# A change to a kernel

A Trainium2 kernel in Tile. Each change is traced through the code before it is run; then its result is given, and at the end why.

## The inputs

From the reference program:

~~~python
kernel_name = 'mk_conv_preact_d4_conv_nchw192_7a8d68'
~~~

The reference program's inputs, by name, type and shape:

~~~text
x: float32 [16, 192, 32, 32]
L0_conv_ln_w: float32 [192]
L0_conv_ln_b: float32 [192]
L0_conv_w_up: float32 [192, 768]
L0_conv_b_up: float32 [768]
L0_conv_conv_k: float32 [384, 4]
L0_conv_conv_b: float32 [384]
L0_conv_w_q: float32 [384, 384]
L0_conv_w_k: float32 [384, 384]
L0_conv_w_i: float32 [1152, 12]
L0_conv_b_i: float32 [12]
L0_conv_w_f: float32 [1152, 12]
L0_conv_b_f: float32 [12]
L0_conv_skip: float32 [384]
L0_conv_mh_w: float32 [384]
L0_conv_mh_b: float32 [384]
L0_conv_w_down: float32 [384, 192]
L0_conv_b_down: float32 [192]
L0_conv_w_lin: float32 [192, 192]
L0_conv_b_lin: float32 [192]
L0_conv_conv2_w: float32 [192, 192, 3, 3]
L0_conv_conv2_b: float32 [192]
L0_conv_bn_g: float32 [192]
L0_conv_bn_b: float32 [192]
L1_conv_preproj_w: float32 [6, 32]
L1_conv_preproj_b: float32 [6]
L1_conv_enc_w: float32 [2, 6, 3]
L1_conv_q_w: float32 [2, 6, 3]
L1_conv_k_w: float32 [2, 6, 3]
L1_conv_q_proj_w: float32 [4, 6]
L1_conv_q_proj_b: float32 [4]
L1_conv_k_proj_w: float32 [4, 6]
L1_conv_k_proj_b: float32 [4]
L1_conv_ln_gamma: float32 [4]
L1_conv_ln_beta: float32 [4]
L1_conv_raw_tau: float32 []
L1_conv_attn_gate: float32 []
L2_conv_w_off: float32 [18, 192, 3, 3]
L2_conv_b_off: float32 [18]
L2_conv_w_def: float32 [192, 1, 3, 3]
L3_conv_w_in: float32 [510, 192, 1, 1]
L3_conv_w_dw: float32 [1020, 1, 3, 3]
L3_conv_fft_w: float32 [510, 1, 1, 2, 2]
L3_conv_w_out: float32 [192, 510, 1, 1]
~~~

## The kernel

This version passes the check below. Parts that the changes do not touch are left out, as marked.

~~~python
import math
from contextlib import ExitStack
from types import SimpleNamespace
import numpy as np
import concourse.bass as bass
import concourse.tile as tile
from concourse import mybir
F32 = mybir.dt.float32
I32 = mybir.dt.int32
AF = mybir.ActivationFunctionType
ALU = mybir.AluOpType
AX = mybir.AxisListType
PSUM = bass.MemoryType.PSUM
ACT = {mybir.EngineType.Activation}
DRAM = bass.MemoryType.DRAM
HW = 1024
HS = 512
def groupstats(nc, pool, mm, cn, x):
    st = pool.tile([96, 2, 2, 6], F32, tag="gnst", name="gnst")
    mv = pool.tile([96, 2, 2], F32, tag="gnmv", name="gnmv")
    for k in range(2):
        for h in range(2):
            nc.vector.bn_stats(st[:, k, h, :], x[k][:, h * HS:(h + 1) * HS])
        nc.vector.bn_aggr(mv[:, k, :], st[:, k, :, :].rearrange("p a b -> p (a b)"))
    yield 1.5
    pg = mm("pgn")
    nc.tensor.matmul(pg[:96, 0:2], cn.g6, mv[:, :, 0], start=True, stop=True)
    yield 1.0
    gm = pool.tile([96, 2], F32, tag="gngm", name="gngm")
    nc.vector.tensor_copy(gm, pg[:96, 0:2])
    dd = pool.tile([96, 2], F32, tag="gndd", name="gndd")
# ... lines 32 to 35 left out
    pv = mm("pgv")
    nc.tensor.matmul(pv[:96, 0:2], cn.g6, dd, start=True, stop=True)
    yield 1.5
    rs = pool.tile([96, 2], F32, tag="gnrs", name="gnrs")
# ... lines 40 to 42 left out
def groupnorm(nc, pool, mm, cn, x, out):
    gm, rs = yield from groupstats(nc, pool, mm, cn, x)
    nm = pool.tile([96, 2], F32, tag="gnnm", name="gnnm")
    nc.vector.scalar_tensor_tensor(nm, gm, -1.0, rs, ALU.mult, ALU.mult)
    yield 1.5
    for k in range(2):
        xk = x[k] if len(out[k].shape) == 2 else x[k].rearrange("p (r w) -> p r w", w=32)
        nc.scalar.activation(out[k], xk, AF.Identity, bias=nm[:, k:k + 1], scale=rs[:, k:k + 1])
V96 = {"bn_g": 0, "bn_b": 1}
V192 = {"ln_w": 0, "ln_b": 1, "b_lin": 2, "b_down": 3, "conv2_b": 4}
V128 = {"b_up": 0, "conv_k": 6, "conv_b": 18, "skip": 21, "mh_w": 24, "mh_b": 27}
def const_cols(nc, pool, cn, vals):
    t = pool.tile([128, len(vals)], F32, name="constcols")
    for j, (name, v) in enumerate(vals):
        nc.vector.memset(t[:, j:j + 1], v)
        setattr(cn, name, t[:, j:j + 1])
def load(nc, pool, ap, name, eng=None):
    t = pool.tile(list(ap.shape), F32, name=name)
    (eng or nc.sync).dma_start(t, ap)
    return t
def weave(streams):
    streams = [[s[2] if len(s) > 2 else 0.0, s[1], s[0]] for s in streams]
    while streams:
        s = min(streams, key=lambda s: s[0])
        try:
            s[0] += next(s[2]) / s[1]
        except StopIteration:
            streams.remove(s)
def phase_a(tc, d, ydram, stats, cn, nb):
    nc = tc.nc
    with ExitStack() as ctx:
        wp = ctx.enter_context(tc.tile_pool(name="a_w", bufs=1))
        pp = ctx.enter_context(tc.tile_pool(name="a_ps", bufs=3, space=PSUM))
        slots = {"pconv": ("cv", 1), "pdown": ("dz", 1), "pz": ("dz", 1)}
        slots.update({n: ("ch", 2) for n in ("pvt", "pkt", "pinter", "pdc", "pintra", "ph")})
        def mm(name):
            tag, bufs = slots.get(name, ("mm", 2))
            return pp.tile([128, 512], F32, tag=tag, name=name, bufs=bufs)
        se = pp.tile([128, 2, 2, 256], F32, tag="se", name="se", bufs=1)
        dp = ctx.enter_context(tc.tile_pool(name="a_d", bufs=1, space=DRAM))
        gd = dp.tile([2 * nb, 4, 12, 128], F32, name="gd")
        qp = ctx.enter_context(tc.tile_pool(name="a_q", bufs=1))
        sctx = ctx.enter_context(ExitStack())
        sp = sctx.enter_context(tc.tile_pool(name="a_s", bufs=1))
# ... lines 87 to 89 left out
        wq = wp.tile([128, 3, 384], F32, name="wq")
        nc.sync.dma_start(wq, d["w_q"].rearrange("(k p) n -> p k n", p=128))
        wk = wp.tile([128, 3, 384], F32, name="wk")
        nc.sync.dma_start(wk, d["w_k"].rearrange("(k p) n -> p k n", p=128))
        wqk = sp.tile([128, 6, 44], F32, name="wqk")
        nc.sync.dma_start(wqk, d["w_if"][0:768].rearrange("(k p) n -> p k n", p=128))
        wif = wp.tile([128, 3, 44], F32, name="wif")
        nc.sync.dma_start(wif, d["w_if"][768:1152].rearrange("(k p) n -> p k n", p=128))
        bif = load(nc, wp, d["b_if"], "bif")
        wdown = wp.tile([128, 3, 256], F32, name="wdown")
        nc.sync.dma_start(wdown, d["w_down"].rearrange("(k p) n -> p k n", p=128))
        wlin = load(nc, wp, d["w_lin"], "wlin")
        wc2 = wp.tile([128, 5, 4, 192], F32, name="wc2")
# ... lines 103 to 108 left out
        ones1 = wp.tile([12, 128], F32, name="ones1")
        nc.vector.memset(ones1, 1.0)
        ones2 = wp.tile([128, 2, 128], F32, name="ones2")
        nc.vector.memset(ones2[:, 0, :], 1.0 / 192.0)
        nc.vector.memset(ones2[:, 1, :], 1.0 / 384.0)
        def c192(n):
            return v192[:, :, V192[n]]
        def c128(n, j):
            o = V128[n] + j
            return v128[:, o:o + 1]
        bup = wp.tile([128, 6], F32, name="bup")
# ... lines 120 to 125 left out
        wup2 = wp.tile([128, 2, 768], F32, name="wup2")
        for k in range(2):
            nc.vector.tensor_scalar_mul(wup2[:, k, :], wup[:, k, :], c192("ln_w")[:, k:k + 1])
        wqT = sp.tile([128, 3, 384], F32, name="wqT")
        nc.sync.dma_start(wqT, d["w_qT"].rearrange("(k p) n -> p k n", p=128))
        wkT = sp.tile([128, 3, 384], F32, name="wkT")
        nc.sync.dma_start(wkT, d["w_kT"].rearrange("(k p) n -> p k n", p=128))
        wg = wp.tile([128, 3, 44], F32, name="wg")
        for m in range(3):
            pb = mm("pwg")
            for k in range(6):
                src = wqT if k < 3 else wkT
                nc.tensor.matmul(pb[:, 0:44], src[:, k % 3, m * 128:(m + 1) * 128], wqk[:, k, :],
                                 start=(k == 0), stop=(k == 5))
            nc.vector.tensor_copy(wg[:, m, :], pb[:, 0:44])
        states = circuits(nc, d, cn, sp, qp)
        sctx.close()
        w0, w1, w2, w3 = (wc2[:, :, j, :] for j in range(4))
# ... lines 144 to 148 left out
        p1 = ctx.enter_context(tc.tile_pool(name="a_1", bufs=1))
        p2 = ctx.enter_context(tc.tile_pool(name="a_2", bufs=2))
        def t512(name):
            return p2.tile([128, HS], F32, tag="t512", name=name, bufs=4)
        v33_ = []
        for i in range(2):
            t = p1.tile([128, 12, 33], F32, name=f"v33{i}")
            nc.vector.memset(t[:, :, 32:33], 1.0)
            v33_.append(t)
        w12 = p1.tile([76, 512], F32, name="w12")
        nc.vector.memset(w12, 0.0)
        qbd = p1.tile([128, 3, 2, 128], F32, name="qbd")
        nc.gpsimd.memset(qbd, 0.0)
        yraw_ = [p1.tile([128, 2, 16, 34], F32, name=f"yraw{i}") for i in range(2)]
        for t in yraw_:
            nc.gpsimd.memset(t, 0.0)
        yt = p1.tile([128, 4, 2, 34, 16], F32, name="yt")
        nc.gpsimd.memset(yt, 0.0)
        bn0 = p1.tile([128, nb, 2, 6], F32, name="bn0")
        bn1 = p1.tile([128, nb, 6], F32, name="bn1")
        cst = p1.tile([128, 3, 132], F32, name="cst")
        SC = 32.0 ** -0.5
        tables = "natural_log_exp_and_others"
        nc.scalar.preload_act_table_set(tables)
        def silu(*aps):
            with tc.manual_schedule(engines=ACT):
                nc.scalar.preload_act_table_set("silu_and_others")
                for ap in aps:
                    nc.scalar.activation(ap, ap, AF.Silu)
                nc.scalar.preload_act_table_set(tables)
        xs = [None] * nb
        prev = SimpleNamespace(xin=None, mc=None)
        def norm192(x):
            st = p2.tile([128, 2, 2, 6], F32, tag="gnst", name="gnst")
            mv = p2.tile([128, 2, 2], F32, tag="gnmv", name="gnmv")
# ... lines 184 to 187 left out
            def groups(name, v):
                p = mm(name)
                for k in range(2):
                    for j, r in ((0, 128), (1, 64)):
                        nc.tensor.matmul(p[:, k:k + 1], g192[:r, j, k, :], v[:r, j:j + 1],
                                         start=(j == 0), stop=(j == 1))
                return p[:, 0:2]
            gm = p2.tile([128, 2], F32, tag="gngm", name="gngm")
            nc.vector.tensor_copy(gm, groups("pgn", mv[:, :, 0]))
            dd = p2.tile([128, 2], F32, tag="gndd", name="gndd")
# ... lines 198 to 200 left out
            rs = p2.tile([128, 2], F32, tag="gnrs", name="gnrs")
# ... lines 202 to 206 left out
        def both(name, w, c0, x):
            p = [mm(name) for _ in range(2)]
            for i in range(2):
                nc.tensor.matmul(p[i], w[:, 0, c0 + i * 128:c0 + (i + 1) * 128], x[:, 0, :], start=True, stop=False)
            for i in range(2):
                r = slice(i * 64, i * 64 + 64)
                nc.tensor.matmul(p[i], w[r, 1, c0 + i * 128:c0 + (i + 1) * 128], x[r, 1, :], start=False, stop=True)
            return p
        def one(name, w, c0, x):
            p = mm(name)
            for k, r in ((0, 128), (1, 64)):
                nc.tensor.matmul(p, w[:r, k, c0:c0 + 128], x[:r, k, :], start=(k == 0), stop=(k == 1))
            return p
        def front(n, o):
            b, hf = n // 2, n % 2
            if hf == 0:
                x = p1.tile([128, 2, HW], F32, tag="x", name="x")
# ... lines 224 to 234 left out
            hn = p2.tile([128, 2, HS], F32, tag="hn", name="hn")
# ... lines 236 to 243 left out
            nc.scalar.activation(rs, rs, AF.Exp, scale=-0.5)
            nc.vector.tensor_mul(hn, hn, rs.unsqueeze(1).to_broadcast([128, 2, HS]))
            yield 9.0
            xin = p2.tile([128, 3, 3 + HS], F32, tag="xin", name="xin")
# ... lines 248 to 252 left out
            xa = p2.tile([128, 3, HS], F32, tag="xa", name="xa")
# ... lines 254 to 265 left out
            lin = p2.tile([128, 2, HS], F32, tag="lin", name="lin")
# ... lines 267 to 275 left out
            gt = p1.tile([44, HS], F32, tag="gt", name="gt")
# ... lines 277 to 279 left out
            gi = p1.tile([12, HS], F32, tag="gi", name="gi")
            nc.vector.tensor_copy(gi, gt[32:44, :])
            gf = gt[0:12, :]
            lf = p1.tile([12, HS], F32, tag="lf", name="lf")
# ... lines 284 to 287 left out
            m_ = p1.tile([12, 1 + HS], F32, tag="m", name="m")
# ... lines 289 to 293 left out
            mc = p2.tile([12, 1], F32, tag="mc", name="mc")
# ... lines 295 to 306 left out
            wt = p1.tile([12, 4, 128], F32, tag="lf", name="wt")
# ... lines 308 to 311 left out
            mch = p1.tile([12, 4], F32, tag="mch", name="mch")
            nc.vector.tensor_copy(mch, w1t[:, :, 0])
            nc.vector.tensor_tensor(w1t, gch, mch.unsqueeze(2).to_broadcast([12, 4, 128]), ALU.add)
            fc = p1.tile([12, 4], F32, tag="fc", name="fc")
# ... lines 316 to 318 left out
            qT = p2.tile([128, 3, HS], F32, tag="qT", name="qT")
            kT = p2.tile([128, 3, HS], F32, tag="kT", name="kT")
            for ct in range(3):
# ... lines 322 to 333 left out
                if ct == 1:
# ... lines 335 to 337 left out
                    wtm = p2.tile([128, 4, 76], F32, tag="wtm", name="wtm")
# ... lines 339 to 343 left out
                    fcb = p2.tile([128, 3, 4], F32, tag="fcb", name="fcb")
# ... lines 345 to 350 left out
        def quotients(c, num, ho):
            cs = slice(c * 128, (c + 1) * 128)
            den = p2.tile([128, 12], F32, tag="den", name="den")
# ... lines 354 to 356 left out
            mu = p2.tile([128, 12], F32, tag="mu", name="mu")
            nc.vector.tensor_reduce(mu, num[:, :, 0:32], AX.X, ALU.add)
            nc.vector.tensor_scalar_mul(mu, mu, 1.0 / 32.0)
            hc = p2.tile([128, 12, 32], F32, tag="hc", name="hc")
# ... lines 361 to 365 left out
            vr = p2.tile([128, 12], F32, tag="vr", name="vr")
# ... lines 367 to 404 left out
        def chunks(n, o):
# ... lines 406 to 409 left out
            for c in range(4):
                cs = slice(c * 128, (c + 1) * 128)
                v33 = v33_[c % 2]
                dm = p2.tile([128, 12, 128], F32, tag="dm", name="dm")
# ... lines 414 to 424 left out
                kw = p1.tile([128, 12, 32], F32, tag="kw", name="kw")
# ... lines 426 to 434 left out
                num = p2.tile([128, 12, 33], F32, tag="num", name="num")
# ... lines 436 to 440 left out
                if not (hf == 1 and c == 3):
# ... lines 442 to 447 left out
                    dc = p1.tile([128, 3, 132], F32, tag="dc", name="dc")
# ... lines 449 to 454 left out
                for ct in range(3):
# ... lines 456 to 462 left out
                    pt = p2.tile([128, 512], F32, tag="pt", name="pt")
# ... lines 464 to 475 left out
                if c == 1:
                    sz = p1.tile([128, 3, HS], F32, tag="sz", name="sz")
# ... lines 478 to 530 left out
        def fronts():
            for n in range(2 * nb):
                yield from front(n, os_[n])
        def recurrences():
            for n in range(2 * nb):
                yield from chunks(n, os_[n])
            yield 3.0
            yield from late.todo
        def convolutions():
            for b in range(nb):
                yield from conv(b)
# ... lines 542 to 546 left out
RV = {"preproj_b": (0, 6), "gamma": (6, 4), "beta": (10, 4), "raw_tau": (14, 1), "gate": (15, 1), "ang": (16, 108)}
def angle_sin(nc, pool, out, v, n, name):
    vi = pool.tile([64, n], I32, name=name + "_i")
    vf = pool.tile([64, n], F32, name=name + "_f")
    nc.vector.tensor_copy(vi, v)
    nc.vector.tensor_copy(vf, vi)
    r = pool.tile([64, n], F32, name=name + "_r")
# ... lines 554 to 561 left out
def circuits(nc, d, cn, p1, p2):
    coef = p2.tile([64, 6, 36], F32, name="q_coef")
    gp, gq, gr, gu, nq, nr = (coef[:, i, :] for i in range(6))
    def gates():
        ang = p1.tile([64, 108], F32, name="ang")
        o, n = RV["ang"]
        nc.sync.dma_start(ang, d["rowvec"][0:1, o:o + n].partition_broadcast(64).rearrange("q o n -> q (o n)"))
        s = p1.tile([64, 108], F32, name="q_s")
        c = p1.tile([64, 108], F32, name="q_c")
        v = p1.tile([64, 108], F32, name="q_v")
        nc.vector.tensor_scalar_mul(v, ang, 0.25 / math.pi)
        angle_sin(nc, p1, s, v, 108, "qs")
        v2 = p1.tile([64, 108], F32, name="q_v2")
# ... lines 575 to 580 left out
        def prod(a, b_, name):
            t = p1.tile([64, 36], F32, name=name)
            nc.vector.tensor_mul(t, a, b_)
            return t
# ... lines 585 to 602 left out
    def fresh(tag="q_st"):
        return p2.tile([64, 3, 64], F32, tag=tag, name="qst", bufs=2)
    def gate(st, i, g):
        hi, lo = 1 << i, 32 >> i
        sc_ = slice(g, g + 1)
        def half(x, b_, comp):
            w = x.rearrange("p c (h b l) -> p (c h) b l", h=hi, b=2)
            return w[:, comp * hi:(comp + 2) * hi, b_, :]
        new = fresh()
        tmp = p2.tile([64, 2, 64], F32, tag="q_tmp", name="qtmp", bufs=1)
# ... lines 613 to 625 left out
    def cnot(st, i, j):
        new = fresh()
        if j == i + 1:
            def part(x, c_, t_):
                return x.rearrange("p k (h c t l) -> p (k h) c t l", h=1 << i, c=2, t=2)[:, :, c_, t_, :]
            def keep(x):
                return x.rearrange("p k (h c m) -> p (k h) c m", h=1 << i, c=2)[:, :, 0, :]
        else:
            def part(x, c_, t_):
                return x.rearrange("p k (t m c) -> p k t m c", t=2, c=2)[:, :, t_, :, c_]
            def keep(x):
                return x.rearrange("p k (m c) -> p (k m) c", c=2)[:, :, 0]
        nc.vector.tensor_copy(keep(new), keep(st))
        nc.vector.tensor_copy(part(new, 1, 0), part(st, 1, 1))
        nc.vector.tensor_copy(part(new, 1, 1), part(st, 1, 0))
        return new
    def pqc(st, which):
        for dpt in range(2):
            for i in range(6):
                st = gate(st, i, which * 12 + dpt * 6 + i)
                yield 1.0
            for i in range(6):
                st = cnot(st, i, (i + 1) % 6)
                if i % 2:
                    yield 0.5
        return st
    def states():
        st = fresh()
        nc.vector.memset(st, 0.0)
        nc.vector.tensor_copy(st[:, 1, :], cn.ident[0:64, 0:64])
        enc = yield from pqc(st, 0)
        ekeep = p2.tile([64, 3, 64], F32, name="q_enc")
        nc.vector.tensor_copy(ekeep, enc)
        for w in range(2):
            st = yield from pqc(ekeep, 1 + w)
            for r in range(2):
                nc.vector.tensor_copy(cn.lqk[r * 64:r * 64 + 64, w, :], st[:, 1:3, :].rearrange("p c l -> p (c l)"))
            yield 1.0
    gates()
    return states()
def phase_b(tc, d, out, ydram, stats, cn, nb):
    nc = tc.nc
    with ExitStack() as ctx:
        wp = ctx.enter_context(tc.tile_pool(name="b_w", bufs=1))
        p1 = ctx.enter_context(tc.tile_pool(name="b_1", bufs=1))
        p2 = ctx.enter_context(tc.tile_pool(name="b_2", bufs=2))
        dp = ctx.enter_context(tc.tile_pool(name="b_d", bufs=1, space=DRAM))
        pp = ctx.enter_context(tc.tile_pool(name="b_ps", bufs=2, space=PSUM))
        def big(name):
            return pp.tile([128, 1024], F32, tag="big", name=name, bufs=2)
        def mm(name):
            return pp.tile([128, 512], F32, tag="mm", name=name, bufs=2)
        def ps(tag):
            return pp.tile([128, 512], F32, tag=tag, name=tag, bufs=1)
        def sb(tag, bufs, n=HW):
            return lambda name: p2.tile([128, n], F32, tag=tag, name=name, bufs=bufs)
        v4, e4, u4 = sb("v4", 5), sb("e4", 3), sb("u4", 3)
        u8 = sb("u8", 2, 2048)
        psit, xp, u384 = sb("psit", 2, HS), sb("xp", 3, HS), sb("u384", 2, 384)
        def pairs(name):
            return p2.tile([128, 2, 192], F32, tag="acc", name=name, bufs=5)
        def xtile(name):
            return p2.tile([96, 2, HW], F32, tag="x", name=name, bufs=2)
        v96 = load(nc, wp, d["v96"], "v96b")
        preproj = load(nc, wp, d["preproj"], "preproj")
        rv = wp.tile([128, 16], F32, name="rv")
        nc.sync.dma_start(rv, d["rowvec"][0:1, 0:16].partition_broadcast(128).rearrange("q o n -> q (o n)"))
        def row(n):
            o, m = RV[n]
            return rv[:, o:o + m]
        zsgn = load(nc, wp, d["zsgn"], "zsgn")
        projT = load(nc, wp, d["projT"], "projT")
        woff = wp.tile([96, 2, 9, 32], F32, name="woff")
        nc.sync.dma_start(woff, d["w_off"].rearrange("(k p) t n -> p k t n", p=96))
        wdef = wp.tile([128, 9, 192], F32, name="wdef")
        nc.sync.dma_start(wdef.rearrange("p t c -> p (t c)"),
                          d["w_def"].partition_broadcast(128).rearrange("q o n -> q (o n)"))
        gridb = wp.tile([128, 8, 18], F32, name="gridb")
        nc.sync.dma_start(gridb.rearrange("p t c -> p (t c)"), d["grid"])
        boff = wp.tile([128, 18], F32, name="boff")
        nc.sync.dma_start(boff, d["b_off"].partition_broadcast(128).rearrange("q n o -> q (n o)"))
        nc.vector.tensor_tensor(gridb, gridb, boff.unsqueeze(1).to_broadcast([128, 8, 18]), ALU.add)
        wdw = wp.tile([128, 24, 4], F32, name="wdw")
        nc.sync.dma_start(wdw[:, :, 0:3], d["w_dw"].rearrange("p (n x) -> p n x", x=3))
# ... lines 710 to 714 left out
        wout = wp.tile([128, 2, 2, 192], F32, name="wout")
        nc.sync.dma_start(wout, d["w_out"])
        win = wp.tile([96, 2, 512], F32, name="win")
        nc.sync.dma_start(win, d["w_in"].rearrange("(k p) a n -> p k (a n)", p=96))
        fft = wp.tile([128, 4, 2, 2], F32, name="fft")
# ... lines 720 to 722 left out
        for w in range(2):
            nc.tensor.matmul(pa[:, w * 4:w * 4 + 4], zsgn, projT[:, w, :], start=True, stop=True)
        amat = wp.tile([128, 2, 52], F32, name="amat")
        nc.vector.memset(amat, 0.0)
        nc.vector.tensor_copy(amat[:, :, 20:24], pa[:, 0:8].rearrange("p (a b) -> p a b", a=2))
        projb = load(nc, wp, d["projb"], "projb")
        tw = wp.tile([128, 8], F32, name="tauw")
# ... lines 730 to 742 left out
        rtau = wp.tile([128, 2], F32, name="rtau")
        nc.vector.reciprocal(rtau[:, 0:1], tw[:, 3:4])
        nc.vector.tensor_scalar_mul(rtau[:, 1:2], rtau[:, 0:1], -1.0)
        nc.vector.tensor_scalar_mul(rtau[:, 0:1], rtau[:, 0:1], 2.0)
        bnst = v4("bnst")[:96, 0:2 * nb * 12].rearrange("p (k b h s) -> p k b h s", k=2, b=nb, h=2)
        nc.sync.dma_start(bnst, stats.rearrange("(k p) b h s -> p k b h s", p=96))
        bn = wp.tile([96, 2, 2], F32, name="bnmv")
        bsc = wp.tile([96, 2], F32, name="bnsc")
        bsh = wp.tile([96, 2], F32, name="bnsh")
        for k in range(2):
            nc.vector.bn_aggr(bn[:, k, :], bnst[:, k, :, :, :].rearrange("p b h s -> p (b h s)"))
        nc.scalar.activation(bsc, bn[:, :, 1], AF.Ln, bias=cn.eps5[:96])
        nc.scalar.activation(bsc, bsc, AF.Exp, scale=-0.5)
        nc.vector.tensor_mul(bsc, bsc, v96[:, :, V96["bn_g"]])
        nc.vector.tensor_mul(bsh, bn[:, :, 0], bsc)
        nc.vector.tensor_sub(bsh, v96[:, :, V96["bn_b"]], bsh)
        xpad = p1.tile([96, 2, 34, 34], F32, name="xpad")
        nc.gpsimd.memset(xpad, 0.0)
        pad = p1.tile([128, 2, 4, 34 * 16], F32, name="pad")
        nc.gpsimd.memset(pad, 0.0)
        vo = [p1.tile([128, 8, 96], F32, name=f"vo{i}") for i in range(2)]
        for t in vo:
            nc.vector.memset(t[:, :, 32:64], 1.0)
        qp, kp = (p1.tile([128, 8, 70], F32, name=name) for name in ("qp", "kp"))
        kt_, qt_ = ([p1.tile([128, HW], F32, name=f"{name}{i}") for i in range(2)] for name in ("kt", "qt"))
        for t in [qp, kp] + kt_ + qt_:
            nc.gpsimd.memset(t, 0.0)
        kd = p1.tile([128, HS], F32, name="kd")
        nc.gpsimd.memset(kd, 0.0)
        for o in (0, 64):
            nc.vector.memset(qp[:, :, o + 4:o + 5], 1.0)
            nc.vector.memset(kp[:, :, o + 5:o + 6], 1.0)
        zero = e4("zero")
        nc.vector.memset(zero[:35, 0:768], 0.0)
        xg = []
        for i in range(2):
            t = dp.tile([1156, 768], F32, name=f"xg{i}")
            nc.sync.dma_start(t[0:4, :], zero[:4, 0:768])
            nc.sync.dma_start(t[1121:1156, :], zero[:35, 0:768])
            xg.append(t)
        xnd = dp.tile([nb, 192, HW], F32, name="xnd")
        mxd = dp.tile([nb * 3, 2, 8 * 128], F32, name="mxd")
        x1d, x2d, x3d = (dp.tile([nb, 192, HW], F32, name=f"x{i}d") for i in range(1, 4))
        def rows(ap):
            return ap.rearrange("p (r w) -> p r w", w=32)
        left = [SimpleNamespace() for _ in range(nb)]
        done = [nb] + [0] * 5
        g = SimpleNamespace(**locals())
        def stream(i, work):
            for b in range(nb):
                assert done[i] > b
                yield from work(g, b, left[b])
                done[i + 1] = b + 1
        nc.scalar.preload_act_table_set("natural_log_exp_and_others")
        weave([(stream(0, vectors), 87.0), (attention(g), 205.8, 1.27), (offsets(g), 140.5, 2.53),
               (gathers(g), 120.0, 2.91), (stream(3, layer3), 136.9, 3.96)])
def vectors(g, b, left):
    nc, cn, p1, p2, d = g.nc, g.cn, g.p1, g.p2, g.d
    big, mm, v4, row = g.big, g.mm, g.v4, g.row
    x = [v4("xb")[:96] for _ in range(2)]
    xn = [v4("y")[:96] for _ in range(2)]
# ... lines 804 to 807 left out
    for k in range(2):
        nc.scalar.activation(xn[k], xn[k], AF.Identity, bias=g.bsh[:, k:k + 1], scale=g.bsc[:, k:k + 1])
        nc.vector.scalar_tensor_tensor(xn[k], xn[k], 0.01, xn[k], ALU.mult, ALU.max)
        xc = x[k].rearrange("p (n c) -> p c n", c=2)
# ... lines 812 to 818 left out
    for tt in range(8):
        for k in range(2):
            nc.tensor.matmul(pq[:, (tt * 2 + k) * 18:(tt * 2 + k) * 18 + 18],
                             xn[k][:, tt * 128:(tt + 1) * 128], g.preproj, start=True, stop=True)
    yield 10.0
    t1, t2 = v4("vec1"), v4("vec2")
    xq = t1[:, 0:288].rearrange("p (n q) -> p n q", q=6)
    nc.vector.tensor_tensor(xq, pq[:, 0:288].rearrange("p (n q) -> p n q", q=6),
                            row("preproj_b").unsqueeze(1).to_broadcast([128, 48, 6]), ALU.add)
    mu = p1.tile([128, 48], F32, tag="xqm", name="xqm")
    nc.vector.tensor_reduce(mu, xq, AX.X, ALU.add)
    nc.vector.tensor_scalar_mul(mu, mu, 1.0 / 6.0)
    nc.vector.tensor_tensor(xq, xq, mu.unsqueeze(2).to_broadcast([128, 48, 6]), ALU.subtract)
    sq = t2[:, 0:288].rearrange("p (n q) -> p n q", q=6)
    nc.vector.tensor_mul(sq, xq, xq)
    sd = p1.tile([128, 48], F32, tag="xqd", name="xqd")
# ... lines 835 to 839 left out
    nc.vector.reciprocal(sd, sd)
    nc.vector.tensor_tensor(xq, xq, sd.unsqueeze(2).to_broadcast([128, 48, 6]), ALU.mult)
    cs = t1[:, 384:960].rearrange("p (g q c) -> p g q c", q=3, c=2)
    csv = cs.rearrange("p g q c -> p (g q) c")
    with g.tc.manual_schedule(engines=ACT):
# ... lines 845 to 851 left out
    yield 10.0
    k4 = t1[:, 0:384].rearrange("p (g a) -> p g a", a=4)
    nc.vector.tensor_tensor(k4.rearrange("p g (a b) -> p g a b", a=2),
                            cs[:, :, 0, :].unsqueeze(3).to_broadcast([128, 96, 2, 2]),
                            cs[:, :, 1, :].unsqueeze(2).to_broadcast([128, 96, 2, 2]), ALU.mult)
    k8 = t2[:, 0:768].rearrange("p (n g a) -> p n g a", g=2, a=8)
    nc.vector.tensor_tensor(k8.rearrange("p n g (a b) -> p (n g) a b", b=2),
                            k4.unsqueeze(3).to_broadcast([128, 96, 4, 2]),
                            cs[:, :, 2, :].unsqueeze(2).to_broadcast([128, 96, 4, 2]), ALU.mult)
    zr = p1.tile([128, HS], F32, tag="zr", name="zr")
    k8v = k8.rearrange("p (t h) g a -> p t h g a", h=6)
    def products(pr):
        psi = v4("psi").rearrange("p (t h a b) -> p t h a b", t=8, h=2, a=8)
        for hh in range(2):
            nc.vector.tensor_tensor(psi[:, :, hh],
                                    k8v[:, :, pr * 2 + hh, 0, :].unsqueeze(3).to_broadcast([128, 8, 8, 8]),
                                    k8v[:, :, pr * 2 + hh, 1, :].unsqueeze(2).to_broadcast([128, 8, 8, 8]), ALU.mult)
        return psi.rearrange("p t h a b -> p t (h a b)")
    psi = products(0)
    for pr in range(3):
        ps = []
        for hf in range(2):
            pt = mm("ppsi")
            for j in range(4):
                nc.tensor.transpose(pt[:, j * 128:(j + 1) * 128], psi[:, hf * 4 + j, :], cn.ident)
            ps.append(g.psit("psiT"))
            nc.scalar.activation(ps[hf], pt, AF.Identity)
            yield 2.0
        prob = {}
        for w in range(2):
            for hf in range(2):
                pc = big("pcirc")
                for hh in range(2):
                    r = slice(hh * 64, hh * 64 + 64)
                    nc.tensor.matmul(pc[:, hh * HS:(hh + 1) * HS], cn.lqk[r, w, :], ps[hf][r, :], start=True, stop=True)
                prob[w, hf] = v4("prob")
                nc.scalar.activation(prob[w, hf], pc, AF.Square)
                yield 2.0
        pz = mm("pz")
        for hh in range(2):
            o = 20 - (pr * 2 + hh) * 4
            for w in range(2):
                for hf in range(2):
                    q = (w * 2 + hf) * 32
                    nc.tensor.matmul(pz[q:q + 32, :], g.amat[:, w, o:o + 32], prob[w, hf][:, hh * HS:(hh + 1) * HS],
                                     start=(hh == 0), stop=(hh == 1))
        yield 3.0
        if pr < 2:
            psi = products(pr + 1)
        if pr == 0:
            nc.scalar.activation(zr, pz, AF.Identity, bias=g.projb)
        else:
            nc.vector.tensor_tensor(zr, zr, pz, ALU.add)
        yield 1.0
    pzt = mm("pzt")
    for j in range(4):
        nc.tensor.transpose(pzt[:, j * 128:(j + 1) * 128], zr[:, j * 128:(j + 1) * 128], cn.ident)
    qk = p2.tile([128, 8, 2, 6, 4], F32, tag="qk", name="qk")
    for w in range(2):
        nc.scalar.activation(qk.rearrange("p (f j) w h d -> p f j w (h d)", f=2)[:, :, :, w, :],
                             pzt.rearrange("p (j w f c) -> p w f j c", j=4, w=2, f=2)[:, w, :, :, 0:24], AF.Identity)
    qf = qk.rearrange("p t w h d -> p (t w h) d")
    m4 = p1.tile([128, 96], F32, tag="m4", name="m4")
    nc.vector.tensor_reduce(m4, qf, AX.X, ALU.add)
    nc.vector.tensor_scalar_mul(m4, m4, 0.25)
    nc.vector.tensor_tensor(qf, qf, m4.unsqueeze(2).to_broadcast([128, 96, 4]), ALU.subtract)
    s4 = t2[:, 0:384].rearrange("p (n d) -> p n d", d=4)
    nc.vector.tensor_mul(s4, qf, qf)
    nc.vector.tensor_reduce(m4, s4, AX.X, ALU.add)
    nc.scalar.activation(m4, m4, AF.Ln, scale=0.25, bias=cn.eps5)
    nc.scalar.activation(m4, m4, AF.Exp, scale=-0.5)
    nc.vector.tensor_tensor(qf, qf, m4.unsqueeze(2).to_broadcast([128, 96, 4]), ALU.mult)
    nc.vector.tensor_tensor(qf, qf, row("gamma").unsqueeze(1).to_broadcast([128, 96, 4]), ALU.mult)
    nc.vector.tensor_tensor(qf, qf, row("beta").unsqueeze(1).to_broadcast([128, 96, 4]), ALU.add)
    kn = t2[:, 0:192].rearrange("p (t h d) -> p t h d", t=8, h=6)
    nc.vector.tensor_mul(kn, qk[:, :, 1], qk[:, :, 1])
    kr = p2.tile([128, 8, 6], F32, tag="kr", name="kr")
    nc.vector.tensor_reduce(kr, kn, AX.X, ALU.add)
    nc.vector.tensor_scalar_mul(kr, kr, g.rtau[:, 1:2])
    left.qk, left.kr = qk, kr
    yield 4.0
def attention(g):
    nc, cn, p2 = g.nc, g.cn, g.p2
    big, e4, row, left = g.big, g.e4, g.row, g.left
    pairs = [(b, pr) for b in range(g.nb) for pr in range(3)]
    def rows_of(src, dst):
        pt = big("paug")
        for j in range(8):
            nc.tensor.transpose(pt[:70, j * 128:(j + 1) * 128], src[:, j, :], cn.ident)
        nc.scalar.activation(dst[:70], pt[:70], AF.Identity)
    def largest(i):
        b, pr = pairs[i]
        assert g.done[1] > b
        qk, kr, vo = left[b].qk, left[b].kr, g.vo[i % 2]
        qp, kp, kT, qT = g.qp, g.kp, g.kt_[i % 2], g.qt_[i % 2]
        xn = g.v4("xn")[:64]
        nc.sync.dma_start(xn, g.xnd[b, pr * 64:pr * 64 + 64, :])
        for hh in range(2):
            h, o = pr * 2 + hh, hh * 64
            nc.vector.tensor_copy(qp[:, :, o:o + 4], qk[:, :, 0, h, :])
            nc.vector.tensor_scalar_mul(kp[:, :, o:o + 4], qk[:, :, 1, h, :], g.rtau[:, 0:1])
            nc.vector.tensor_copy(kp[:, :, o + 4], kr[:, :, h])
        yield 2.0
        rows_of(kp, kT)
        nc.gpsimd.tensor_sub(g.kd[:70], kT[:70, HS:], kT[:70, :HS])
        rows_of(qp, qT)
        yield 3.0
        pv = g.mm("pv").rearrange("p (t h e) -> p t h e", t=8, h=2)
        for tt in range(8):
            nc.tensor.transpose(pv[:, tt].rearrange("p h e -> p (h e)"), xn[:, tt * 128:(tt + 1) * 128],
                                cn.ident[:64, :64])
        for hh in range(2):
            nc.scalar.activation(vo[:, :, hh * 64:hh * 64 + 32], pv[:, :, hh, :], AF.Copy, scale=row("gate"))
        yield 2.0
        mx = p2.tile([128, 2, 8], F32, tag="mx", name="mx")
        for tt in range(8):
            pd, pm = None, None
            for src in (g.kd, kT):
                pm = big("pmax")
                for hh in range(2):
                    r = slice(hh * 64, hh * 64 + 64)
                    nc.tensor.matmul(pm[:, hh * HS:(hh + 1) * HS], qT[r, tt * 128:(tt + 1) * 128], src[r, 0:HS],
                                     start=True, stop=True)
                if pd is None:
                    pd, up = pm, e4("up")
                    nc.scalar.activation(up, pd, AF.Relu)
                    yield 1.2
            for hh in range(2):
                s = slice(hh * HS, (hh + 1) * HS)
                nc.vector.tensor_tensor_reduce(up[:, s], pm[:, s], up[:, s], 1.0, -3e38, ALU.add, ALU.max,
                                               mx[:, hh, tt:tt + 1])
            yield 1.2
        pm = g.mm("pmq")
        nc.tensor.transpose(pm[:16, 0:128], mx.rearrange("p h t -> p (h t)"), cn.ident)
        mr = p2.tile([16, 128], F32, tag="mr", name="mr")
        nc.scalar.activation(mr, pm[:16, 0:128], AF.Identity, scale=-1.0)
        nc.sync.dma_start(g.mxd[i].rearrange("h (t n) -> (h t) n", t=8), mr)
        for hh in range(2):
            nc.sync.dma_start(qT[hh * 64 + 5:hh * 64 + 6, :], g.mxd[i, hh:hh + 1, :])
        yield 1.0
    todo = SimpleNamespace(sums=lambda: None, ends=iter(()))
    def values(i):
        b, pr = pairs[i]
        kT, qT, vo = g.kt_[i % 2], g.qt_[i % 2], g.vo[i % 2]
        for hf in range(2):
            s = slice(hf * HS, (hf + 1) * HS)
            po = []
            def weigh(tt, pe, po=po):
                if tt == 0:
                    po.append(g.ps("pav"))
                for hh in range(2):
                    nc.tensor.matmul(po[0][hh * 64:hh * 64 + 64], vo[:, tt, hh * 32:hh * 32 + 64],
                                     pe[:, hh * HS:(hh + 1) * HS], start=(tt == 0), stop=(tt == 7))
            last = None
            for tt in range(8):
                ps = big("pscore")
                for hh in range(2):
                    r = slice(hh * 64, hh * 64 + 64)
                    nc.tensor.matmul(ps[:, hh * HS:(hh + 1) * HS], kT[r, tt * 128:(tt + 1) * 128], qT[r, s],
                                     start=True, stop=True)
                pe = e4("pexp")
                nc.scalar.activation(pe, ps, AF.Exp)
                yield 1.2
                if tt == 0:
                    todo.sums()
                else:
                    weigh(*last)
                    if tt == 1:
                        yield from todo.ends
                last = tt, pe
                yield 1.2
            pc = p2.tile([128, HS], F32, tag="pavc", name="pavc", bufs=1)
            rd = p2.tile([128, HS], F32, tag="rd", name="rd", bufs=1)
            parts = [(slice(0, 32), slice(32, 64)), (slice(96, 128), slice(64, 96))]
            def sums(last=last, weigh=weigh, po=po, pc=pc, rd=rd):
                weigh(*last)
                nc.scalar.activation(pc, po[0], AF.Identity)
                for num, den in parts:
                    nc.scalar.activation(rd[num, :], pc[den], AF.Ln)
                    nc.scalar.activation(rd[num, :], rd[num, :], AF.Exp, scale=-1.0)
            def ends(hf=hf, s=s, pc=pc, rd=rd):
                if pr + hf == 0:
                    left[b].x = g.xtile("att")
                att = left[b].x
                for hh, (num, den) in enumerate(parts):
                    h = pr * 2 + hh
                    nc.vector.tensor_tensor(att[(h % 3) * 32:(h % 3) * 32 + 32, h // 3, s], pc[num], rd[num, :],
                                            ALU.mult)
                yield 1.0
                if pr + hf == 3:
                    for k in range(2):
                        x1 = g.v4("x1")[:96]
                        nc.sync.dma_start(x1, g.x1d[b, k * 96:k * 96 + 96, :])
                        nc.vector.tensor_add(att[:, k, :], att[:, k, :], x1)
                        nc.sync.dma_start(g.x2d[b, k * 96:k * 96 + 96, :], att[:, k, :])
                        yield 1.5
                    g.done[2] = b + 1
            todo.sums, todo.ends = sums, ends()
    yield from largest(0)
    for i in range(len(pairs)):
        ahead = largest(i + 1) if i + 1 < len(pairs) else iter(())
        for n, cost in enumerate(values(i)):
            yield cost
            if n % 4 < 3:
# ... lines 1056 to 1060 left out
def offsets(g):
    for b in range(g.nb):
        assert g.done[2] > b and g.done[3] + 2 > b
        spent = 0.0
        for cost in layer2_offsets(g, b, g.left[b]):
            spent += cost
            yield cost
        g.done[5] = b + 1
        while spent < 140.0:
            spent += 1.0
            yield 1.0
def gathers(g):
    late = SimpleNamespace(tail=iter(()))
    for b in range(g.nb):
        assert g.done[5] > b
        yield from layer2_gathers(g, b, g.left[b], late)
    yield from late.tail
def layer2_offsets(g, b, left):
    nc, cn, p1, p2, mm = g.nc, g.cn, g.p1, g.p2, g.mm
    xpad, x = g.xpad, left.x
    xg = g.xg[b % 2]
    norm = groupnorm(nc, p2, mm, cn, [x[:, k, :] for k in range(2)],
# ... lines 1083 to 1085 left out
    def table(xt, cr, u, t0, n, q):
        dst = bass.AP(tensor=xg.tensor, offset=xg.offset + (u + 128 * t0 + q) * 768 + cr * 192,
                      ap=[[768, 128 - q], [128 * 768, n], [1, 192]])
        nc.sync.dma_start(dst, xt[q:])
    flat = xpad.rearrange("p k r w -> p k (r w)")
    for t2 in range(5):
        n = min(2, 9 - t2 * 2)
        pv = mm("pxt")
        for j in range(n):
            o = 4 + (t2 * 2 + j) * 128
            for k in range(2):
                nc.tensor.transpose(pv[:, (j * 2 + k) * 96:(j * 2 + k) * 96 + 96], flat[:, k, o:o + 128],
                                    cn.ident[:96, :96])
        xt = g.pairs("xt")
        nc.scalar.activation(xt[:, 0:n, :], pv[:, 0:n * 192].rearrange("p (t c) -> p t c", t=n), AF.Identity)
        for cr, sh in enumerate((0, 1, 34, 35)):
            if sh > 4 and t2 == 0:
                table(xt[:, 0:1, :], cr, 4 - sh, 0, 1, sh - 4)
                table(xt[:, 1:2, :], cr, 4 - sh, 1, 1, 0)
            else:
                table(xt[:, 0:n, :], cr, 4 - sh, t2 * 2, n, 0)
        yield 1.5
    po = mm("poffc")
# ... lines 1109 to 1117 left out
    ot = g.xp("ot")
    nc.scalar.activation(ot, po, AF.Identity)
    yield 2.0
    pf = mm("poff")
    for j in range(4):
        nc.tensor.transpose(pf[:, j * 128:(j + 1) * 128], ot[:, j * 128:(j + 1) * 128], cn.ident)
    yield 4.0
    n = 144
    pos = p1.tile([128, n], F32, tag="pos", name="pos")
# ... lines 1127 to 1131 left out
    fi = p1.tile([128, n], I32, tag="fi", name="fi")
    nc.vector.tensor_copy(fi, pos)
    fl = p1.tile([128, n], F32, tag="fl", name="fl")
    nc.vector.tensor_copy(fl, fi)
    t1 = p1.tile([128, n], F32, tag="t1", name="t1")
    nc.vector.tensor_tensor(t1, fl, pos, ALU.is_gt)
    nc.vector.tensor_sub(fl, fl, t1)
    nc.vector.tensor_sub(pos, pos, fl)
    nc.vector.tensor_scalar(t1, pos, -1.0, 1.0, ALU.mult, ALU.add)
    flv = fl.rearrange("p (n c) -> p n c", c=2)
    iv = p1.tile([128, n // 2], F32, tag="iv", name="iv")
    nc.vector.scalar_tensor_tensor(iv, flv[:, :, 0], 34.0, flv[:, :, 1], ALU.mult, ALU.add)
    ix = p2.tile([128, n // 2], I32, tag="ix", name="ix")
    nc.vector.tensor_scalar_add(ix, iv, 35.0)
    w4 = p2.tile([128, 4, n // 2], F32, tag="w4", name="w4")
    pv_ = pos.rearrange("p (n c) -> p n c", c=2)
    qv_ = t1.rearrange("p (n c) -> p n c", c=2)
    for cr in range(4):
        nc.vector.tensor_mul(w4[:, cr, :], (pv_ if cr // 2 else qv_)[:, :, 0], (pv_ if cr % 2 else qv_)[:, :, 1])
    left.ix, left.w4 = ix, w4
    yield 6.0
def layer2_gathers(g, b, left, late):
    nc, cn, p2, mm = g.nc, g.cn, g.p2, g.mm
    xg, ix, w4 = g.xg[b % 2], left.ix, left.w4
    taps = [(block, t) for block in range(4) for t in range(9)]
    def read(n):
        block, t = taps[n]
        part = []
        for j in range(2):
            c = (block * 2 + j) * 9 + t
            gt = p2.tile([128, 768], F32, tag="gt", name="gt", bufs=6)
            nc.gpsimd.indirect_dma_start(out=gt, out_offset=None, in_=xg,
                                         in_offset=bass.IndirectOffsetOnAxis(ap=ix[:, c:c + 1], axis=0))
            part.append((j, gt, c))
        return part
    def first(part):
        acc = g.pairs("acc")
        for j, gt, c in part:
            nc.scalar.activation(acc[:, j, :], gt[:, 0:192], AF.Copy, scale=w4[:, 0, c:c + 1])
        return acc
    def tail(block, po):
        df = g.u384("df")
        nc.scalar.activation(df, po[:, 0:384], AF.Identity)
        s = slice(block * 256, block * 256 + 256)
        x = g.xp("x2")[:96].rearrange("p (k s) -> p k s", k=2)
        nc.sync.dma_start(x, g.x2d[b, :, s].rearrange("(k p) s -> p k s", p=96))
        yield 1.0
        pt = mm("pdt")[:96].rearrange("p (k s) -> p k s", k=2)
        for k in range(2):
            for j in range(2):
                nc.tensor.transpose(pt[:, k, j * 128:(j + 1) * 128],
                                    df[:, j * 192 + k * 96:j * 192 + k * 96 + 96], cn.ident)
        yield 1.0
        nc.vector.tensor_add(x, x, pt)
        nc.sync.dma_start(g.x3d[b, :, s].rearrange("(k p) s -> p k s", p=96), x)
        if block == 3:
# ... lines 1188 to 1190 left out
    firsts = [first(reads[0])]
    for n, (block, t) in enumerate(taps):
        if n + 2 < len(taps):
            reads.append(read(n + 2))
        acc, part = firsts[n], reads[n]
        for cr in range(1, 4):
            for j, gt, c in part:
                nc.vector.scalar_tensor_tensor(acc[:, j, :], gt[:, cr * 192:(cr + 1) * 192], w4[:, cr, c:c + 1],
                                               acc[:, j, :], ALU.mult, ALU.add)
        nc.vector.tensor_mul(acc, acc, g.wdef[:, t, :].unsqueeze(1).to_broadcast([128, 2, 192]))
        if t == 0:
            yield from late.tail
            po = g.ps("pdef")
        nc.tensor.matmul(po[:, 0:384], cn.ident, acc.rearrange("p j c -> p (j c)"), start=(t == 0), stop=(t == 8))
        yield 1.5
        if n + 1 < len(taps):
# ... lines 1207 to 1210 left out
def layer3(g, b, left):
    nc, cn, p2 = g.nc, g.cn, g.p2
# ... lines 1213 to 1224 left out
    for j in range(2):
        rv_ = sv[j].rearrange("p (k y r w) -> p (k y) r w", k=2, r=2, w=16)
        for i, op in enumerate((ALU.add, ALU.subtract)):
            nc.vector.tensor_tensor(hd[:, i, j, :, :].rearrange("p k (y w) -> p (k y) w", w=16),
                                    rv_[:, :, 0, :], rv_[:, :, 1, :], op)
    yield 7.0
    gm, rs = yield from stats
    nm = p2.tile([96, 2], F32, tag="gnnm", name="gnnm")
    nc.vector.scalar_tensor_tensor(nm, gm, -4.0, rs, ALU.mult, ALU.mult)
    hf_ = hdt.rearrange("p (f k n) -> p f k n", f=4, k=2)
    for k in range(2):
        nc.scalar.activation(hf_[:, 0, k, :], hf_[:, 0, k, :], AF.Identity, bias=nm[:, k:k + 1], scale=rs[:, k:k + 1])
        nc.scalar.activation(hf_[:, 1:4, k, :], hf_[:, 1:4, k, :], AF.Copy, scale=rs[:, k:k + 1])
    yield 2.0
# ... lines 1239 to 1282 left out
            def step(ab, v, dy, out, add, act=False):
                o = ((ab * 2 + gt) * 2 + eo) * 3 + dy
                src, w = g.pad[:, ab, v, dy * 16:dy * 16 + HS], g.wdw[:, o, (1, 2, 0, 3)[v]:(1, 2, 0, 3)[v] + 1]
                if act:
                    nc.scalar.activation(out, src, AF.Copy, scale=w)
                else:
                    nc.vector.scalar_tensor_tensor(out, src, w, add, ALU.mult, ALU.add)
# ... lines 1290 to 1311 left out
    def total(m, s, po):
        xo = g.xp("xo")[:96]
        nc.sync.dma_start(xo, g.x3d[b, m * 96:m * 96 + 96, s])
        xc = xo.rearrange("p (n c) -> p c n", c=2)
        nc.vector.tensor_add(xc, xc, po[:96].rearrange("p (c n) -> p c n", c=2))
        nc.sync.dma_start(g.out[b, m * 96:m * 96 + 96, s], xo)
# ... lines 1318 to 1327 left out
def network(tc, d, out, nb):
    nc = tc.nc
    with ExitStack() as ctx:
        cp = ctx.enter_context(tc.tile_pool(name="c_1", bufs=1))
        dp = ctx.enter_context(tc.tile_pool(name="c_d", bufs=1, space=DRAM))
        cn = SimpleNamespace()
        cn.ident = load(nc, cp, d["ident"], "ident")
        cn.g6 = load(nc, cp, d["g6"], "g6")
        const_cols(nc, cp, cn, [("eps5", 1e-5), ("one", 1.0), ("lnsc", -0.5 * math.log(32.0)), ("hpi", math.pi / 2)])
        cn.lqk = cp.tile([128, 2, 128], F32, name="lqk")
        ydram = dp.tile([nb, 192, 2, HS], F32, name="ydram")
        stats = dp.tile([192, nb, 2, 6], F32, name="stats")
        phase_a(tc, d, ydram, stats, cn, nb)
        phase_b(tc, d, out, ydram, stats, cn, nb)
def pack(inp):
# ... lines 1343 to 1347 left out
    nb = f["x"].shape[0]
    a = {"x": f["x"].reshape(nb, 192, 1024)}
    last = np.r_[0:192, 128:192]
    def parts(v):
        v = v[last]
        return v.reshape(2, 128, *v.shape[1:]).swapaxes(0, 1)
# ... lines 1354 to 1356 left out
    def c128(v):
        return v.reshape(-1, 128).T
# ... lines 1359 to 1388 left out
    pb[:, :, 0:24] = np.tile(np.stack([L1["q_proj_b"], L1["k_proj_b"]])[:, None], (1, 2, 6))
# ... lines 1390 to 1432 left out
def kernel(**inputs):
    import concourse.bacc as bacc
    from concourse.bass_utils import run_bass_kernel_spmd
    arrays = pack(inputs)
    nb = arrays["x"].shape[0]
    nc = bacc.Bacc("TRN2", target_bir_lowering=False, num_devices=1)
    d = {k: nc.dram_tensor(k + "_in", v.shape, F32, kind="ExternalInput").ap() for k, v in arrays.items()}
    out = nc.dram_tensor("out", [nb, 192, HW], F32, kind="ExternalOutput").ap()
    with tile.TileContext(nc) as tc:
        network(tc, d, out, nb)
    r = run_bass_kernel_spmd(nc, [{k + "_in": v for k, v in arrays.items()}], core_ids=[0])
    return r.results[0]["out"].reshape(nb, 192, 32, 32)
~~~

## The check

Each version is built for the chip and then run in the instruction-level simulator with its race detector on. The run must end, and the outputs must be finite and agree with the reference within bounds. A version can fail by a data race, a semaphore race, a deadlock, NaN or inf, wrong values, a read of memory that it has not written, or a refusal by the build. The simulator fills memory that was never written with NaN and refuses most reads of bytes that still belong to an earlier tile. Tile gives a tile its slot at its first write; tiles of one tag take their slots in the order in which the code first writes them, while other ready work may be reordered; a deadlock over slots is found when the kernel is built.

## Change 1, to the kernel above

~~~diff
--- before.py
+++ after.py
@@ -7,6 +7,7 @@
 from concourse import mybir
 F32 = mybir.dt.float32
 I32 = mybir.dt.int32
+BF16 = mybir.dt.bfloat16
 AF = mybir.ActivationFunctionType
 ALU = mybir.AluOpType
 AX = mybir.AxisListType
@@ -763,15 +764,15 @@
         vo = [p1.tile([128, 8, 96], F32, name=f"vo{i}") for i in range(2)]
         for t in vo:
             nc.vector.memset(t[:, :, 32:64], 1.0)
-        qp, kp = (p1.tile([128, 8, 70], F32, name=name) for name in ("qp", "kp"))
-        kt_, qt_ = ([p1.tile([128, HW], F32, name=f"{name}{i}") for i in range(2)] for name in ("kt", "qt"))
-        for t in [qp, kp] + kt_ + qt_:
+        qp, kp, kdp = (p1.tile([128, n, 128], BF16, name=name) for name, n in (("qp", 8), ("kp", 8), ("kdp", 4)))
+        kt_, qt_ = ([p1.tile([128, HW], BF16, name=f"{name}{i}") for i in range(2)] for name in ("kt", "qt"))
+        kd = p1.tile([128, HS], BF16, name="kd")
+        for t in [qp, kp, kdp]:
             nc.gpsimd.memset(t, 0.0)
-        kd = p1.tile([128, HS], F32, name="kd")
-        nc.gpsimd.memset(kd, 0.0)
         for o in (0, 64):
-            nc.vector.memset(qp[:, :, o + 4:o + 5], 1.0)
-            nc.vector.memset(kp[:, :, o + 5:o + 6], 1.0)
+            nc.vector.memset(kp[:, :, o + 45:o + 48], 1.0)
+        identb = wp.tile([128, 128], BF16, name="identb")
+        nc.vector.tensor_copy(identb, cn.ident)
         zero = e4("zero")
         nc.vector.memset(zero[:35, 0:768], 0.0)
         xg = []
@@ -781,7 +782,7 @@
             nc.sync.dma_start(t[1121:1156, :], zero[:35, 0:768])
             xg.append(t)
         xnd = dp.tile([nb, 192, HW], F32, name="xnd")
-        mxd = dp.tile([nb * 3, 2, 8 * 128], F32, name="mxd")
+        mxd = dp.tile([nb * 3, 2, 3, 8 * 128], BF16, name="mxd")
         x1d, x2d, x3d = (dp.tile([nb, 192, HW], F32, name=f"x{i}d") for i in range(1, 4))
         def rows(ap):
             return ap.rearrange("p (r w) -> p r w", w=32)
@@ -906,7 +907,7 @@
     pzt = mm("pzt")
     for j in range(4):
         nc.tensor.transpose(pzt[:, j * 128:(j + 1) * 128], zr[:, j * 128:(j + 1) * 128], cn.ident)
-    qk = p2.tile([128, 8, 2, 6, 4], F32, tag="qk", name="qk")
+    qk = p1.tile([128, 8, 2, 6, 4], F32, tag="qk", name="qk")
     for w in range(2):
         nc.scalar.activation(qk.rearrange("p (f j) w h d -> p f j w (h d)", f=2)[:, :, :, w, :],
                              pzt.rearrange("p (j w f c) -> p w f j c", j=4, w=2, f=2)[:, w, :, :, 0:24], AF.Identity)
@@ -925,36 +926,55 @@
     nc.vector.tensor_tensor(qf, qf, row("beta").unsqueeze(1).to_broadcast([128, 96, 4]), ALU.add)
     kn = t2[:, 0:192].rearrange("p (t h d) -> p t h d", t=8, h=6)
     nc.vector.tensor_mul(kn, qk[:, :, 1], qk[:, :, 1])
-    kr = p2.tile([128, 8, 6], F32, tag="kr", name="kr")
+    kr = p1.tile([128, 8, 6], F32, tag="kr", name="kr")
     nc.vector.tensor_reduce(kr, kn, AX.X, ALU.add)
-    nc.vector.tensor_scalar_mul(kr, kr, g.rtau[:, 1:2])
-    left.qk, left.kr = qk, kr
+    aug = t1[:, 0:480].rearrange("p (t h c) -> p t h c", t=8, h=6)
+    nc.vector.tensor_copy(aug[:, :, :, 0:4], qk[:, :, 0])
+    nc.vector.memset(aug[:, :, :, 4], 1.0)
+    nc.vector.tensor_scalar_mul(aug[:, :, :, 5:9], qk[:, :, 1], g.rtau[:, 0:1])
+    nc.vector.tensor_scalar_mul(aug[:, :, :, 9], kr, g.rtau[:, 1:2])
+    nc.vector.tensor_sub(t1[:, 480:600].rearrange("p (t h c) -> p t h c", t=4, h=6), aug[:, 4:8, :, 5:10],
+                         aug[:, 0:4, :, 5:10])
+    left.parts = p2.tile([128, 3, 600], BF16, tag="parts", name="parts")
+    thirds(nc.vector, t1[:, 0:600], [left.parts[:, i, :] for i in range(3)])
     yield 4.0
+def thirds(eng, x, parts):
+    for i, part in enumerate(parts):
+        eng.tensor_copy(part, x)
+        if i < 2:
+            eng.tensor_sub(x, x, part)
 def attention(g):
     nc, cn, p2 = g.nc, g.cn, g.p2
     big, e4, row, left = g.big, g.e4, g.row, g.left
     pairs = [(b, pr) for b in range(g.nb) for pr in range(3)]
     def rows_of(src, dst):
-        pt = big("paug")
-        for j in range(8):
-            nc.tensor.transpose(pt[:70, j * 128:(j + 1) * 128], src[:, j, :], cn.ident)
-        nc.scalar.activation(dst[:70], pt[:70], AF.Identity)
+        n = src.shape[1]
+        pt = big("paug")[:, 0:n * 128]
+        for j in range(n):
+            nc.tensor.matmul(pt[:, j * 128:(j + 1) * 128], src[:, j, :], g.identb, start=True, stop=True)
+        nc.scalar.activation(dst, pt, AF.Identity)
     def largest(i):
         b, pr = pairs[i]
         assert g.done[1] > b
-        qk, kr, vo = left[b].qk, left[b].kr, g.vo[i % 2]
-        qp, kp, kT, qT = g.qp, g.kp, g.kt_[i % 2], g.qt_[i % 2]
+        parts, vo = left[b].parts, g.vo[i % 2]
+        kT, qT = g.kt_[i % 2], g.qt_[i % 2]
         xn = g.v4("xn")[:64]
         nc.sync.dma_start(xn, g.xnd[b, pr * 64:pr * 64 + 64, :])
         for hh in range(2):
             h, o = pr * 2 + hh, hh * 64
-            nc.vector.tensor_copy(qp[:, :, o:o + 4], qk[:, :, 0, h, :])
-            nc.vector.tensor_scalar_mul(kp[:, :, o:o + 4], qk[:, :, 1, h, :], g.rtau[:, 0:1])
-            nc.vector.tensor_copy(kp[:, :, o + 4], kr[:, :, h])
+            for j in range(3):
+                key = parts[:, j, 0:480].rearrange("p (t h c) -> p t h c", t=8, h=6)[:, :, h, :]
+                diff = parts[:, j, 480:600].rearrange("p (t h c) -> p t h c", t=4, h=6)[:, :, h, :]
+                nc.gpsimd.tensor_copy(g.kp[:, :, o:o + 45].rearrange("p t (i j c) -> p t i j c", i=3, j=3)[:, :, :, j, :],
+                                      key[:, :, 5:10].unsqueeze(2).to_broadcast([128, 8, 3, 5]))
+                nc.gpsimd.tensor_copy(g.kdp[:, :, o:o + 45].rearrange("p t (i j c) -> p t i j c", i=3, j=3)[:, :, :, j, :],
+                                      diff.unsqueeze(2).to_broadcast([128, 4, 3, 5]))
+                nc.gpsimd.tensor_copy(g.qp[:, :, o:o + 45].rearrange("p t (i j c) -> p t i j c", i=3, j=3)[:, :, j],
+                                      key[:, :, 0:5].unsqueeze(2).to_broadcast([128, 8, 3, 5]))
         yield 2.0
-        rows_of(kp, kT)
-        nc.gpsimd.tensor_sub(g.kd[:70], kT[:70, HS:], kT[:70, :HS])
-        rows_of(qp, qT)
+        rows_of(g.kp, kT)
+        rows_of(g.kdp, g.kd)
+        rows_of(g.qp, qT)
         yield 3.0
         pv = g.mm("pv").rearrange("p (t h e) -> p t h e", t=8, h=2)
         for tt in range(8):
@@ -985,9 +1005,12 @@
         nc.tensor.transpose(pm[:16, 0:128], mx.rearrange("p h t -> p (h t)"), cn.ident)
         mr = p2.tile([16, 128], F32, tag="mr", name="mr")
         nc.scalar.activation(mr, pm[:16, 0:128], AF.Identity, scale=-1.0)
-        nc.sync.dma_start(g.mxd[i].rearrange("h (t n) -> (h t) n", t=8), mr)
+        mp = p2.tile([16, 3, 128], BF16, tag="mp", name="mp")
+        thirds(nc.vector, mr, [mp[:, j, :] for j in range(3)])
         for hh in range(2):
-            nc.sync.dma_start(qT[hh * 64 + 5:hh * 64 + 6, :], g.mxd[i, hh:hh + 1, :])
+            nc.sync.dma_start(g.mxd[i, hh].rearrange("j (t n) -> t j n", t=8), mp[hh * 8:hh * 8 + 8])
+        for hh in range(2):
+            nc.sync.dma_start(qT[hh * 64 + 45:hh * 64 + 48, :], g.mxd[i, hh])
         yield 1.0
     todo = SimpleNamespace(sums=lambda: None, ends=iter(()))
     def values(i):
~~~

### Trace

1. The diff in order.
 - `BF16` is added as a module name.
 - `qp`, `kp`, `kdp` become [128, 8/8/4, 128] BF16. `kt_`, `qt_` and `kd` become BF16, and their memsets go. The ones move to `kp` columns `o+45:o+48`, and `identb` is new.
 - `mxd` becomes [nb*3, 2, 3, 1024] BF16.
 - `qk` and `kr` move from `p2` to `p1`.
 - The end of `vectors` builds `aug` in `t1[:, 0:480]` and differences in `t1[:, 480:600]`. `thirds` then splits both into `left.parts` (tag `parts`, [128, 3, 600] BF16).
 - `rows_of` uses matmuls against `identb`. `largest` fills the operands with GpSimd copies.
 - The maximum is split into `mp`, goes through DRAM, and lands in three rows of `qT` per head.

2. The widths. `t1` is `v4("vec1")`, 1024 columns. 480 / (8·6) = 10 columns per head: 0..3 q, 4 one, 5..8 scaled k, 9 scaled `kr`. 120 / (4·6) = 5, matching `aug[:, 4:8, :, 5:10]` minus `aug[:, 0:4, :, 5:10]`. All 600 columns are written before `thirds` reads them. The columns are right.

3. The product layout, first trip (hh=0, o=0, j=0). `kp` at (i, 0, c) receives key part 0 for every i; `qp` at `[:, :, 0]`, meaning i=0, receives query part 0 for every j. Over j=0..2 all 45 columns are filled, and the contraction sums all nine part products. For hh=1, o=64, columns 64..108 are filled. In `kdp`, columns 45..47 stay zero, so the difference carries no maximum, as required. The copies have at most three free dims of sizes 8, 3, 5 (4, 3, 5 for `kdp`), all in SBUF, so GpSimd may take them.

4. Are removed memsets missed? `rows_of` computes `src[:, j, :]` transposed, 128 rows by 128 columns. `nc.scalar.activation(dst, pt, AF.Identity)` covers all 128 rows; n=8 gives 1024 columns for `kT` and `qT`, n=4 gives 512 for `kd`. Every byte is written before the score matmuls. Each matmul output is 128 fp32 columns inside one bank, and the values are already BF16, so the conversion loses nothing. Closed by that activation line.

5. The maximum rows. `rows_of(g.qp, qT)` first puts zeros in rows 45..47 and 109..111, since the copies into `qp` stop at column 44. `mr` is 16 by 128; `mp[hh*8:hh*8+8]` is [8, 3, 128] and the destination view `t j n` is [8, 3, 128]. The return read is [3, 1024] into three rows, BF16 on both sides, so no cast occurs on the sync queue. Those rows meet the ones in `kp`. Tile orders the DRAM write before the read through its tensor tracking.

6. Space falls: `kt_`/`qt_` shrink 16384 to 8192 bytes and `kd` by 1024; `qk`/`kr` shed 1728. `parts` adds 7200, `mp` 1536, `qp`/`kp`/`kdp` 640 and `identb` 256. The sum is a small decrease.

7. `qk` and `kr` with one buffer: does another stream still read them? `largest` now takes only `left[b].parts`, and the last reads of `qk` and `kr` are in `vectors` itself. One slot suffices.

8. Lifetime of `t1`. Before the change its last printed read is the `k8` product, which reads `cs[:, :, 2, :]` in `t1[:, 384:960]`. Now `aug = t1[:, 0:480]` uses the same tile after the `pr` loop, so there is no release in between. `t2` already lived that long: `k8` is read by `products(1)` and `products(2)`, and `s4` and `kn` use it at the end. Does tag `v4`, with `sb("v4", 5)`, still fit?

9. Trip pr=0, slot by slot. `t1` and `t2` hold two. `psi` takes a third and is released after the transposes of both `hf`, which come before any `prob`. Then `prob[w, hf] = v4("prob")` is first written for (0,0), (0,1), (1,0), (1,1). Slots: `t1`, `t2`, three probs = 5. The fourth `prob` has no slot. Before the change `t1` had been released: `t2` plus four probs was exactly 5.

10. Can a slot free up? `t1` waits for `aug`, which follows `qk`, which follows `pzt`, which needs `zr`, which needs every `pz`. `t2` waits for `products(1)` and later. `prob[0,0]` is last read by its hh=1 matmul. The loop order is `for hh`, then `for w`, then `for hf`: the hh=0 matmul of `prob[1,1]` precedes the hh=1 matmul of `prob[0,0]`. In that order the fourth `prob` waits for `prob[0,0]`, which waits for a matmul that reads the fourth `prob`. This is a cycle.

11. Could reordering break the cycle? The four (w, hf) pairs write separate quadrants `pz[q:q+32]`, so by data alone both matmuls of `prob[0,0]` could run early. But all eight write one bank of one `pz` tile, and Tile's bank tracker gives two TensorE instructions on a bank their queue order. That keeps the hh=1 matmul behind all the hh=0 ones. The escape remains only if that edge is not made across quadrants.

12. Is the count softened by other `v4` users? `xb` and `y` are over by the first `prob`, as far as printed lines show; `xn` and `x1` only add demand. Lines 804–807 and 812–818 are left out, and cannot lower the six needed. The second and third trips have the same count, since `t2` is still needed after pr=2.

13. Other places. `thirds` mixes an F32 and a BF16 input on VectorE, with F32 output for the subtraction; the engine computes in FP32 internally. Three BF16 parts keep nearly all of the FP32 mantissa, so values would hold. The `parts` tag has two buffers, as `qk` had before.

14. The layout, precision and initialisation hold. The one fault is the lengthened life of `t1`: six live tiles in five `v4` slots already on the first batch, independent of timing under queue order in the bank. The forecast is a slot deadlock found when the kernel is built.

Verdict before the run: it deadlocks (chance of passing: 10 in 100).

### Result

The version deadlocked.

~~~text
DeadlockException: Deadlock detected!
Tile prob_20802 (needed by I-20803, InstActivation from kernel.py::889) is waiting for a slot of tag 'v4' of pool 'b_2' (bufs=5); all of that tag's slots are held by prob_20787, prob_20792, prob_20797, vec1_20739, vec2_20740.
If the tiles on a line above must be live at the same time, raise bufs= for their tag or give some of them another tag.
  line 1464, in kernel: with tile.TileContext(nc) as tc:
~~~

## Trying a fix

Steps 8 to 10 found this: `vec1_20739` and `vec2_20740` are `t1` and `t2`, the three held `prob` tiles are step 9's, and `prob_20802` is the sixth in `bufs=5`. `aug` needs storage already live after the loop: `t2`, free once `kr` has been reduced from `kn`.

~~~diff
--- before.py
+++ after.py
@@ -929,13 +929,13 @@
     kr = p1.tile([128, 8, 6], F32, tag="kr", name="kr")
     nc.vector.tensor_reduce(kr, kn, AX.X, ALU.add)
-    aug = t1[:, 0:480].rearrange("p (t h c) -> p t h c", t=8, h=6)
+    aug = t2[:, 0:480].rearrange("p (t h c) -> p t h c", t=8, h=6)
     nc.vector.tensor_copy(aug[:, :, :, 0:4], qk[:, :, 0])
     nc.vector.memset(aug[:, :, :, 4], 1.0)
     nc.vector.tensor_scalar_mul(aug[:, :, :, 5:9], qk[:, :, 1], g.rtau[:, 0:1])
     nc.vector.tensor_scalar_mul(aug[:, :, :, 9], kr, g.rtau[:, 1:2])
-    nc.vector.tensor_sub(t1[:, 480:600].rearrange("p (t h c) -> p t h c", t=4, h=6), aug[:, 4:8, :, 5:10],
+    nc.vector.tensor_sub(t2[:, 480:600].rearrange("p (t h c) -> p t h c", t=4, h=6), aug[:, 4:8, :, 5:10],
                          aug[:, 0:4, :, 5:10])
     left.parts = p2.tile([128, 3, 600], BF16, tag="parts", name="parts")
-    thirds(nc.vector, t1[:, 0:600], [left.parts[:, i, :] for i in range(3)])
+    thirds(nc.vector, t2[:, 0:600], [left.parts[:, i, :] for i in range(3)])
     yield 4.0
 def thirds(eng, x, parts):
~~~

`t1` again ends at the `k8` product, so `t2` and four `prob` tiles fill the five slots. `aug` overwrites `kn` only after `tensor_reduce` into `kr`; columns 0 to 599 fit in 1024, and no space is added. `t2` now lasts until `thirds` gets its `parts` slot, which earlier attention work should have freed. The remaining risk is an error in the new operands or bounds that the deadlock hid; a pass is likely. Chance of passing: 87 in 100.

The patched version passed the check.

The pass confirms that `t1` no longer holds a slot through the loop, and that the outputs computed from the new operands meet the bounds; the patched version was not run on a chip. The patch cures the fault and keeps the whole change. It gives up letting `aug` be written before `kn` has been read. "needs storage already live after the loop" is too strong: a tile first written after the loop would avoid this cycle too.

## Why change 1 failed

A tile keeps its slot until its last use, so one late use counts against every tile of its tag that is first written in between. The limit of five comes from `sb("v4", 5)`, and the cycle from the order of the `pz` loops. Before the change, the last printed read of `t1` was `cs[:, :, 2, :]` for `k8`, ahead of every `prob`, and only `t2` spanned the loop.

On a chip. The build stops while the instructions are being ordered, so no program exists and nothing reaches a chip.

The trace in hindsight. Steps 9 and 10 decided it, and both hold: the count of live tiles, and the order of the `pz` matmuls that closes the cycle. Step 11 left one escape open, that matmuls of one `pz` bank in different quadrants might be reordered; the deadlock shows that this did not free a slot. Step 12's statement that `xb` and `y` are over rests on left-out lines, but the message lists neither as a holder. Recounted, step 6 saves 10944 bytes per partition and adds 9632, a decrease of 1312 before padding. The patched version keeps the operand layout, the splitting by `thirds` and the one-buffer `qk` and `kr`, so what steps 3 to 7 and 13 concluded about them stood up to the check.

To carry over. When a change gives a tile a later last use, recount the live tiles of its tag at every point between its former last use and the new one, above all in a loop whose matmul order keeps several tiles of that tag alive together.
